# A change to a kernel

A Trainium2 kernel in raw Bass. Each change is traced through the code before it is run; then its result is given, and at the end why.

## The inputs

The reference program's inputs, by name, type and shape:

~~~text
x: float32 [12500, 256]
src: int32 [200000]
dst: int32 [200000]
L0_gnn_W_neigh: float32 [256, 256]
L0_gnn_W_self: float32 [256, 256]
L0_gnn_b_self: float32 [256]
L1_gnn_W0: float32 [256, 256]
L1_gnn_al0: float32 [4, 64]
L1_gnn_ar0: float32 [4, 64]
L1_gnn_b0: float32 [256]
L1_gnn_W1: float32 [256, 256]
L1_gnn_al1: float32 [4, 64]
L1_gnn_ar1: float32 [4, 64]
L1_gnn_b1: float32 [256]
~~~

## The kernel

This version passes the check below. Parts that the changes do not touch are left out, as marked.

~~~python
from contextlib import ExitStack
import concourse.bass as bass
from concourse import mybir
F32 = mybir.dt.float32
I32 = mybir.dt.int32
ACT = mybir.ActivationFunctionType
ALU = mybir.AluOpType
AX = mybir.AxisListType
P = 128
NODES, D, EDGES = 12500, 256, 200000
HEADS, HD = 4, 64
NT = -(-NODES // P)
# ... lines 13 to 26 left out
AW = HEADS * (HD + 1)
ROW = AW + 2 * HEADS
ACC_TILES = NT + 2
GROUP, HALF = 14, 7
NG = NT // GROUP
# ... lines 32 to 38 left out
def gnn_kernel(nc, x, src, dst, w_neigh, w_self, b_self,
               w0, al0, ar0, b0, w1, al1, ar1, b1, out):
    ctx = ExitStack()
    with ctx:
# ... lines 43 to 61 left out
        h0_tab = dram("h0_tab", (NPAD, D))
        z_tab = dram("z_tab", (NPAD, ROW))
        x1_tab = dram("x1_tab", (NPAD, D))
        hin_tab = dram("hin_tab", (NPAD, D))
# ... lines 66 to 71 left out
        acc = sb("acc", [P, ACC_TILES * AW])
# ... lines 73 to 83 left out
        before = sb("before", [P, P])
# ... lines 85 to 91 left out
        wsT = sb("wsT", [P, 2, D])
        wnT = sb("wnT", [P, 2, D])
        wz = [sb(f"wz{i}", [P, 2, D + 2 * HEADS]) for i in range(2)]
        attn = [sb(f"attn{i}", [P, 2, 2 * HEADS]) for i in range(2)]
        bias = [sb(f"bias{i}", [P, D]) for i in range(3)]
        soft = sb("soft", [P, 2 * SLOTS * D + D + 256])
# ... lines 98 to 129 left out
        self_x = soft[:, 0:SLOTS * D].rearrange("p (s d) -> p s d", s=SLOTS)
        self_h = soft[:, SLOTS * D:2 * SLOTS * D].rearrange("p (s d) -> p s d", s=SLOTS)
        self_hT = soft[:, 2 * SLOTS * D:2 * SLOTS * D + D]
        flat = slots[:, :, :, :].rearrange("p a b c -> p (a b c)")
        H = HALF * D
        in_a = flat[:, 0:2 * H].rearrange("p (s t d) -> p s t d", s=2, t=HALF)
        in_b = flat[:, 2 * H:4 * H].rearrange("p (s t d) -> p s t d", s=2, t=HALF)
        z_out = flat[:, 4 * H:4 * H + 2 * HALF * ROW].rearrange("p (s t d) -> p s t d", s=2, t=HALF)
        hot = onehot[:, :, :, :].rearrange("p a b c -> p (a b c)")
        lhs = hot[:, 0:1024].rearrange("p (s c) -> p s c", s=2)
        tmp_a = hot[:, 1024:1536].rearrange("p (s c) -> p s c", s=2)
        tmp_b = hot[:, 1536:2048].rearrange("p (s c) -> p s c", s=2)
        accf = acc[:, :]
        def loop(eng, start, end):
            return nc.Fori(start, end, engines=bass.OrderedEngineSet([eng.engine]), hint_back_edge=True)
        def acc_cols(tile, lo, n):
            return accf[:, bass.ds(tile * AW + lo, n)]
# ... lines 147 to 158 left out
        raw = [in_a[:, i, :, :].rearrange("p t d -> p (t d)")[:, 0:2 * D]
               .rearrange("p (c d) -> p c d", c=2) for i in range(2)]
        wT = in_b[:, 0, :, :].rearrange("p t d -> p (t d)")[:, 0:2 * D].rearrange("p (c d) -> p c d", c=2)
        lane_i = in_b[:, 1, 0, :].bitcast(I32)
        with nc.Block() as block:
# ... lines 164 to 182 left out
            def _(sp):
                n = 0
                for w, to in ((w_self, raw[0]), (w_neigh, raw[1]),
                              (w0, wz[0][:, :, 0:D]), (w1, wz[1][:, :, 0:D])):
                    sp.dma_start(to, w.rearrange("(c p) d -> p c d", p=P)).then_inc(s_wload, 16)
                    n += 16
                for i, b in enumerate((b_self, b0, b1)):
                    sp.dma_start(bias[i][:, :], b.unsqueeze(0).broadcast_to([P, D])).then_inc(s_wload, 16)
                    n += 16
                sp.wait_ge(s_wzero, 2)
                with nc.allow_non_contiguous_dma(reason="columns of the attention vectors, once"):
                    for i, pairs in enumerate(((al0, ar0), (al1, ar1))):
                        for j, a in enumerate(pairs):
                            for h in range(HEADS):
                                lo = (h % 2) * HD
                                c = j * HEADS + h
                                sp.dma_start(attn[i][lo:lo + HD, h // 2, c:c + 1],
# ... lines 200 to 207 left out
        with nc.Block() as block:
            @block.vector
            def _(dve):
                sq = ident[0:ROWS, 0:ROWS]
                nc.vector.tensor_reduce(out=tile_mask[:, :], in_=sq.rearrange("p (h t) -> p t h", h=HEADS),
                                        axis=AX.X, op=ALU.add)
                nc.vector.tensor_reduce(out=head_mask[:, :], in_=sq.rearrange("p (h t) -> p h t", h=HEADS),
                                        axis=AX.X, op=ALU.add)
# ... lines 216 to 219 left out
                for n, (kind, _, to) in enumerate(jobs):
# ... lines 221 to 223 left out
                    view = (to if kind == "T" else wT)[:, :, :]
                    nc.vector.tensor_copy(view.rearrange("p c d -> p (c d)"), ps_x[:, :]).then_inc(s_wc, 1)
                    if kind == "Z":
                        dve.wait_ge(s_wv, to + 1)
                        nc.vector.tensor_copy(wz[to][:, :, D:D + 2 * HEADS],
                                              ps_w[:, 0:16].rearrange("p (c a) -> p c a", c=2)).then_inc(s_mk, 1)
            @block.tensor
            def _(pe):
                for n, (kind, w, to) in enumerate(jobs):
                    if n:
                        pe.wait_ge(s_wc, n)
                    for a in range(2):
                        for b in range(2):
                            last = nc.tensor.transpose(ps_x[:, b * D + a * P:b * D + a * P + P],
                                                       w[:, a, b * P:b * P + P], ident[:, :])
                    last.then_inc(s_wt, 1)
                    if kind == "Z":
                        pe.wait_ge(s_wc, n + 1)
                        if to:
                            pe.wait_ge(s_mk, to)
                        for a in range(2):
                            for b in range(2):
                                last = nc.tensor.matmul(ps_w[:, a * 8:a * 8 + 8], wT[:, b, a * P:a * P + P],
                                                        attn[to][:, b, :], start=(b == 0), stop=(b == 1))
                        last.then_inc(s_wv, 1)
        cols = [0]
        def edge_buf(n, dt=F32):
            v = accf[0:NCH, cols[0]:cols[0] + n]
# ... lines 252 to 272 left out
        zero_view = accf[:, 16384:16384 + EPAD * HEADS // P]
        with nc.Block() as block:
# ... lines 275 to 283 left out
            def _(sp):
                sp.wait_ge(s_pad, 5)
                rows = bass.AP(tensor=dst.tensor, offset=CE - 1, ap=[[CE, whole - 1], [1, CE + 2]])
# ... lines 287 to 293 left out
                with nc.allow_non_contiguous_dma(reason="an edge per quad, once"):
                    sp.dma_start(d_last[0:whole, :], bass.AP(tensor=dst.tensor, offset=QE - 1,
                                                             ap=[[CE, whole], [QE, QUADS]])).then_inc(s_eload, 16)
                    sp.dma_start(d_last[whole:whole + 1, 0:rest // QE],
                                 bass.AP(tensor=dst.tensor, offset=whole * CE + QE - 1,
# ... lines 299 to 302 left out
        with nc.Block() as block:
            @block.vector
            def _(dve):
# ... lines 306 to 318 left out
                V.tensor_scalar(same_f, start_f[:, 0:CE], -1.0, 1.0, ALU.mult, ALU.add)
# ... lines 320 to 330 left out
        with nc.Block() as block:
# ... lines 332 to 364 left out
            def _(dve):
                V = nc.vector
                for j in range(2 * CT):
                    dve.wait_ge(s_eT, j + 1)
                    to, done = ((src_t, s_sT), (negrel, s_dT))[j % 2]
                    V.tensor_copy(to[:, :].rearrange("p (c t) -> p c t", t=CT)[:, :, j // 2],
# ... lines 371 to 380 left out
                V.tensor_scalar(rounds_i[:, :], old[0:1, 0:1], 1.0, None, ALU.add).then_inc(s_sp, 1)
# ... lines 382 to 392 left out
        def half_load(sp, tab, buf, g, half, done, rows_limit):
# ... lines 394 to 399 left out
            else:
                v = tab[bass.ds((g * 2 + half) * HALF * P, HALF * P), :]
                sp.dma_start(buf[:, half, :, :], v.rearrange("(t p) d -> p t d", p=P)).then_inc(done, 16)
        def store_rows(tab, g, half):
            return tab[bass.ds((g * 2 + half) * HALF * P, HALF * P), :].rearrange("(t p) d -> p t d", p=P)
# ... lines 405 to 412 left out
        with nc.Block() as block:
            @block.gpsimd
            def _(pool):
                pool.memset(in_a[:, :, :, :], 0.0).then_inc(s_xz, 1)
                pool.memset(accf, 0.0)
            @block.sync
            def _(sp):
# ... lines 420 to 422 left out
                def store(g, half):
                    sp.wait_ge(s_relu, g * GROUP + half * HALF + HALF)
                    sp.dma_start(store_rows(h0_tab, g, half), in_b[:, half, :, :]).then_inc(s_h0[half], 16)
                load(0, 0)
                load(0, 1)
                with loop(sp, 0, NG - 2) as g:
# ... lines 429 to 440 left out
            def _(dve):
# ... lines 442 to 458 left out
                with loop(dve, 1, NG - 1) as g:
# ... lines 460 to 464 left out
            def _(act):
                def half_relu(g, half, wait_store):
# ... lines 467 to 473 left out
                    for j in range(HALF):
                        nc.scalar.activation(in_b[:, half, j, :], in_a[:, half, j, :], ACT.Relu,
                                             bias=nbias[:, t0 + j:t0 + j + 1],
                                             scale=rstd[:, t0 + j:t0 + j + 1]).then_inc(s_relu, 1)
                for half in range(2):
                    half_relu(0, half, False)
                with loop(act, 1, NG) as g:
# ... lines 481 to 483 left out
        def aggregate(name, table, gat):
            width = ROW if gat else D
            cols_in = AW if gat else D + 1
# ... lines 487 to 507 left out
            with nc.Block() as block:
                @block.vector
                def _(dve):
                    if not gat:
                        nc.vector.memset(slots[:, :, :, D:D + 1], 1.0)
# ... lines 513 to 515 left out
            with nc.Fori(0, rounds) as rnd:
                with nc.Block() as block:
                    @block.sync
                    def _(sp):
                        n0 = sp.snap(rnd * NCH)
                        turn0 = [sp.snap(rnd * u) for u in USES]
                        def self_store(g, k):
                            n = SLOTS * g + k
                            sp.wait_ge(s["self_sum"], n0 + n + 1)
                            sp.dma_start(x1_tab[bass.ds(n * P, P), :], self_x[:, k, :]).then_inc(s["self_stored"][k], 16)
                        def self_load(g, k, peeled, last):
# ... lines 527 to 532 left out
                            else:
                                sp.dma_start(self_x[:, k, :], x[bass.ds(n * P, P), :]).then_inc(s["self_in"][k], 16)
                            sp.dma_start(self_h[:, k, :], h0_tab[bass.ds(n * P, P), :]).then_inc(s["self_in"][k], 16)
                        def load(g, k, peeled, last=False):
# ... lines 537 to 539 left out
                            sp.dma_start(idx[:, k, :], src_t[:, bass.ds(n * CT, CT)]).then_inc(s["idx"][k], 16)
                            if gat:
                                if not peeled:
                                    sp.wait_ge(s["weights"], n0 + n - (SLOTS - 1))
                                sp.dma_start(pen[:, k, :], pen_rows[bass.ds(n, 1), :, :, :]
                                             .rearrange("c h t p -> (c h t) p")).then_inc(s["tables"][k], 16)
                                sp.dma_start(er[:, k, :], er_rows[bass.ds(n, 1), :, :]
                                             .rearrange("c h (t p) -> (c h t) p", p=P)).then_inc(s["tables"][k], 16)
                                sp.dma_start(chain_pen[:, k, :], chain_tab[bass.ds(n, 1), :]
# ... lines 549 to 553 left out
                        with loop(sp, 1, ITER) as g:
# ... lines 555 to 565 left out
                    def _(pool):
                        turn0 = [pool.snap(rnd * u) for u in USES]
                        n0 = pool.snap(rnd * NCH)
                        def gather(g, k, peeled):
# ... lines 570 to 572 left out
                            for q in range(QUADS):
# ... lines 574 to 576 left out
                                for t in range(q * QT, q * QT + QT):
                                    pool.indirect_dma_start(
                                        slots[:, k, t, 0:width], None, table,
                                        bass.IndirectOffsetOnAxis(ap=idx[:, k, t:t + 1], axis=0),
# ... lines 581 to 583 left out
                        with loop(pool, 1, ITER) as g:
# ... lines 585 to 589 left out
                    def _(act):
                        n0 = act.snap(rnd * NCH)
                        def one_hot(g, k, q, free):
# ... lines 593 to 596 left out
                            for t in range(QT):
                                col = n * CT + q * QT + t
                                nc.scalar.activation(onehot[:, b, t, :], lanes[:, :], ACT.Abs,
                                                     bias=negrel[:, bass.ds(col, 1)]).then_inc(s["wz0"], 1)
                            act.wait_ge(s["wz0"], CT * (n0 + n) + q * QT + QT)
                            nc.scalar.activation(onehot[:, b, :, :], onehot[:, b, :, :], ACT.Relu,
                                                 bias=one_c[:, 0:1], scale=-1.0).then_inc(s["onehot"], 1)
                        def weigh(n):
                            act.wait_ge(s["arg"], n + 1)
                            act.wait_ge(s["old_arg"], n + 1)
                            nc.scalar.activation(wrow[:, :], wexp[:, :], ACT.Exp).then_inc(s["weights"], 1)
                        def self_copy(n, first):
# ... lines 609 to 611 left out
                            nc.scalar.activation(self_hT, ps_x[:, 0:D], ACT.Copy).then_inc(s["self_cp"], 1)
# ... lines 613 to 631 left out
                        with loop(act, 1, ITER) as g:
# ... lines 633 to 637 left out
                    def _(pe):
# ... lines 639 to 670 left out
                        def self_products(n, first):
# ... lines 672 to 674 left out
                            for c in range(2):
                                last = T.matmul(ps_w[:, 0:D], self_hT[:, c * P:c * P + P], wsT[:, c, :],
# ... lines 677 to 732 left out
                        with loop(pe, 1, ITER) as g:
# ... lines 734 to 738 left out
                    def _(dve):
# ... lines 740 to 742 left out
                        def add(g, k, q, first):
                            qn = QUADS * (n0 + SLOTS * g + k) + q
                            base = dve.value_load(base_row[0:1, bass.ds(QUADS * (SLOTS * g + k) + q, 1)],
# ... lines 746 to 751 left out
                            to = accf[:, bass.ds(base * AW, 2 * AW)].rearrange("p (w c) -> p w c", w=2)[:, :, 0:cols_in]
                            V.tensor_tensor(to, to, pair[q % 2][:, :, 0:cols_in], ALU.add).then_inc(s["added"], 1)
                        def self_bias(g, k, n):
                            dve.wait_ge(s["self_in"][k], 32 * (turn0[k] + g) + 32)
                            V.tensor_tensor(self_x[:, k, :], self_x[:, k, :], bias[0][:, :],
                                            ALU.add).then_inc(s["self_bias"], 1)
                        def self_sum(k, n):
                            dve.wait_ge(s["self_bias"], n + 1)
                            dve.wait_ge(s["self_mm"], n + 1)
                            V.tensor_tensor(self_x[:, k, :], self_x[:, k, :], ps_w[:, 0:D],
                                            ALU.add).then_inc(s["self_sum"], 1)
                        def scans(k, left, right, out_f, out_b, done_f, done_b):
                            V.tensor_tensor_scan(out_f[:, :], pen[:, k, 0:P], ps_x[0:ROWS, 0:P], left,
                                                 ALU.add, ALU.max).then_inc(s[done_f], 1)
                            V.tensor_tensor_scan(out_b[:, P - 1::-1], pen[:, k, P:0:-1], ps_x[0:ROWS, P - 1::-1], right,
                                                 ALU.add, ALU.max).then_inc(s[done_b], 1)
                        def pack_el(g, k, n):
                            dve.wait_ge(s["rows"][k], 16 * CT * g + 16 * CT)
                            V.tensor_copy(el_cols[:, :].rearrange("p (h t) -> p h t", h=HEADS),
                                          slots[:, k, :, AW:AW + HEADS].rearrange("p t h -> p h t")
# ... lines 772 to 782 left out
                        def carries(k, n, peeled=False):
# ... lines 784 to 787 left out
                            V.tensor_tensor_scan(carry[:, 2 * CT:CT:-1], chain_pen[:, k, 2 * CT - 1:CT - 1:-1],
                                                 ps_c[0:HEADS, 2 * CT - 1:CT - 1:-1], NEG,
                                                 ALU.add, ALU.max).then_inc(s["carry_bwd"], 1)
                            dve.wait_ge(s["carry_old"], n + 1)
                            V.tensor_tensor_scan(carry[:, 1:CT + 1], chain_pen[:, k, 0:CT], ps_c[0:HEADS, 0:CT],
                                                 carry[:, 0:1], ALU.add, ALU.max).then_inc(s["carry_fwd"], 1)
                        def exponents(k, n):
                            dve.wait_ge(s["carry_rows"], n + 1)
                            for side, done in ((0, "in_left"), (1, "in_right")):
                                V.tensor_tensor_reduce(out=scrap[:, side, :], in0=ps_c[0:ROWS, 64 + side * CT:64 + side * CT + CT],
                                                       in1=tile_mask[:, :], scale=1.0, scalar=0.0, op0=ALU.mult,
                                                       op1=ALU.add, accum_out=edge_in[:, side:side + 1]).then_inc(s[done], 1)
                            V.tensor_tensor(logit[:, 0, :], er[:, k, :], ps_x[0:ROWS, 0:P], ALU.add).then_inc(s["e"], 1)
# ... lines 801 to 803 left out
                            V.tensor_tensor(old[:, 0:1], edge_in[:, 0:1], er[:, k, 0:1], ALU.add).then_inc(s["old_e"], 1)
# ... lines 805 to 811 left out
                            V.tensor_tensor(logit[:, 1, :], scan_f[:, :], er[:, k, :], ALU.add).then_inc(s["e_max"], 1)
# ... lines 813 to 821 left out
                        def scale(k, q, n):
                            dve.wait_ge(s["w_cols"], n + 1)
                            v = slots[:, k, q * QT:(q + 1) * QT, 0:AW].rearrange("p t (h d) -> p t h d", h=HEADS)
                            w = ps_w[:, 0:ROWS].rearrange("p (h t) -> p t h", h=HEADS)[:, q * QT:(q + 1) * QT, :]
                            V.tensor_tensor(v, v, w.unsqueeze(3).broadcast_to([P, QT, HEADS, HD + 1]),
# ... lines 827 to 831 left out
                        def rescale_acc(g, k, n, peeled=False):
                            base = dve.value_load(base_row[0:1, bass.ds(QUADS * (SLOTS * g + k), 1)],
                                                  min_val=0, max_val=NT)
                            dve.wait_ge(s["r_cols"], n + 1)
                            V.tensor_scalar(rescale[:, :], ps_d[:, 0:HEADS], 1.0, None, ALU.add).then_inc(s["rescale"], 1)
# ... lines 837 to 839 left out
                            v = accf[:, bass.ds(base * AW, AW)].rearrange("p (h d) -> p h d", h=HEADS)
                            V.tensor_tensor(v, v, rescale[:, :].unsqueeze(2).broadcast_to([P, HEADS, HD + 1]),
                                            ALU.mult).then_inc(s["rescaled"], 1)
                        def chunk(g, k, more=True, first=False):
# ... lines 844 to 848 left out
                            add(g, k, 0, first)
# ... lines 850 to 852 left out
                            add(g, k, 1, first)
# ... lines 854 to 857 left out
                            add(g, k, 2, first)
                            if not gat:
                                self_sum(k, n)
                            if more:
                                scale(k1, 0, n + 1)
                                r_minus_1(n + 1)
                                scale(k1, 1, n + 1)
                            add(g, k, 3, first)
                            if more:
                                scale(k1, 2, n + 1)
                                scale(k1, 3, n + 1)
                                rescale_acc(g1, k1, n + 1)
                        if gat:
# ... lines 871 to 874 left out
                            for q in range(QUADS):
                                scale(0, q, n0)
# ... lines 877 to 880 left out
                        with loop(dve, 1, ITER) as g:
# ... lines 882 to 885 left out
                with nc.Block() as block:
                    @block.vector
                    def _(dve):
# ... lines 889 to 891 left out
                        V.tensor_scalar(lanes[:, :], lanes[:, :], float(WIN), None, ALU.add)
                        V.tensor_copy(row_f, base_row[:, :]).then_inc(b0_, 1)
                        dve.wait_ge(b0_, 3 * rnd + 1)
                        V.tensor_scalar(row_f, row_f, 2.0, float(NT), ALU.add, ALU.min).then_inc(b0_, 1)
# ... lines 896 to 918 left out
        pos_f = tmp_a[:, 0, 0:NT]
        tot_f = tmp_b[:, 0, 0:NT]
        cum_f = tmp_b[:, 1, 0:NT]
        zer_f = tmp_a[:, 1, 0:NT]
        with nc.Block() as block:
            @block.vector
            def _(dve):
# ... lines 926 to 932 left out
                then(V.tensor_copy(deg[:, :], accf.rearrange("p (t c) -> p t c", c=AW)[:, 0:NT, D]))
# ... lines 934 to 937 left out
                then(V.tensor_tensor_scan(cum_f, zer_f, tot_f, 0.0, ALU.add, ALU.add))
                then(V.tensor_tensor(cum_f, cum_f, tot_f, ALU.subtract))
                then(V.tensor_tensor(pos_f, cum_f, ps_x[:, 0:NT], ALU.add))
# ... lines 941 to 958 left out
        with nc.Block() as block:
            @block.sync
            def _(sp):
# ... lines 962 to 971 left out
                with loop(sp, 0, NG - 1) as g:
# ... lines 973 to 980 left out
            def _(dve):
                V = nc.vector
                def mean(g, j, first):
                    if not (first and j < 2):
                        dve.wait_ge(s_tr, g * GROUP + j - 1)
                    V.tensor_scalar(tmp_b[:, j % 2, :], acc_cols(g * GROUP + j, 0, D), deg_inv[:, bass.ds(g * GROUP + j, 1)], None, ALU.mult).then_inc(s_mean, 1)
                def finish(g, j):
# ... lines 988 to 990 left out
                    V.tensor_tensor(v, v, ps_w[:, 0:D] if j % 2 else ps_d[:, 0:D], ALU.add).then_inc(s_x1, 1)
                    dve.wait_ge(s_x1, t + 1)
                    V.bn_stats(stats[:, j, :], v).then_inc(s_st, 1)
                def aggregate_stats(g):
                    dve.wait_ge(s_st, g * GROUP + GROUP)
                    dve.sem_inc(dve_turn, 1)
                    for j in range(GROUP):
                        V.bn_aggr(mvg[:, j, :], stats[:, j, :]).then_inc(s_ag, 1)
                    dve.wait_ge(s_ag, g * GROUP + GROUP)
                    V.tensor_copy(mv[:, bass.ds(g * GROUP, GROUP), :], mvg[:, :, :]).then_inc(s_mv, 1)
                mean(0, 0, True)
                mean(0, 1, True)
                def group(g, first, last=False):
                    for j in range(GROUP):
                        if j == 0 or j == HALF:
                            dve.wait_ge(s_in[j // HALF], 16 * g + 16)
                        if not (last and j >= GROUP - 2):
                            mean(*((g, j + 2) if j + 2 < GROUP else (g + 1, j + 2 - GROUP)), False)
                        finish(g, j)
                    aggregate_stats(g)
                    dve.wait_ge(s_mv, g + 1)
                group(0, True)
                with loop(dve, 1, NG - 1) as g:
                    group(g, False)
                group(NG - 1, False, last=True)
            @block.tensor
            def _(pe):
                T = nc.tensor
                def transposes(g, j, first):
                    t = g * GROUP + j
                    pe.wait_ge(s_mean, t + 1)
                    if not (first and j < 2):
                        pe.wait_ge(s_cp, t - 1)
                    to = pair[j % 2][:, 0, :]
                    for c in range(2):
                        last = T.transpose(to[:, c * P:c * P + P], tmp_b[:, j % 2, c * P:c * P + P], ident[:, :])
                    last.then_inc(s_tr, 1)
                def products(g, j, first):
                    t = g * GROUP + j
                    pe.wait_ge(s_cp, t + 1)
                    if not (first and j < 2):
                        pe.wait_ge(s_x1, t - 1)
                    to = ps_w if j % 2 else ps_d
                    for c in range(2):
                        last = T.matmul(to[:, 0:D], lhs[:, j % 2, c * P:c * P + P], wnT[:, c, :],
                                        start=(c == 0), stop=(c == 1))
                    last.then_inc(s_mm, 1)
                def group(g, first, last=False):
                    for j in range(GROUP):
                        nxt = (g, j + 1) if j + 1 < GROUP else (g + 1, 0)
                        if not (last and j == GROUP - 1):
                            transposes(*nxt, first and j + 1 < GROUP)
                        products(g, j, first)
                transposes(0, 0, True)
                group(0, True)
                with loop(pe, 1, NG - 1) as g:
                    group(g, False)
                group(NG - 1, False, last=True)
            @block.scalar
            def _(act):
                def copies(g, first):
                    for j in range(GROUP):
                        t = g * GROUP + j
                        act.wait_ge(s_tr, t + 1)
                        if not (first and j < 2):
                            act.wait_ge(s_mm, t - 1)
                        nc.scalar.activation(lhs[:, j % 2, 0:D], pair[j % 2][:, 0, 0:D], ACT.Copy).then_inc(s_cp, 1)
                copies(0, True)
                with loop(act, 1, NG) as g:
                    copies(g, False)
        s_sq = sem("s_sq")
        with nc.Block() as block:
            @block.scalar
            def _(act):
                nc.scalar.activation(rstd[:, :], mv[:, :, 1], ACT.Sqrt, bias=eps_c[:, 0:1]).then_inc(s_sq, 1)
            @block.vector
            def _(dve):
                dve.wait_ge(s_sq, 1)
                nc.vector.reciprocal(rstd[:, :], rstd[:, :]).then_inc(s_sq, 1)
                dve.wait_ge(s_sq, 2)
                nc.vector.scalar_tensor_tensor(out=nbias[:, :], in0=mv[:, :, 0], scalar=-1.0, in1=rstd[:, :],
                                               op0=ALU.mult, op1=ALU.mult)
                nc.vector.memset(z_out, 1.0)
# ... lines 1074 to 1080 stand in the diff
            s_hout = [stage_sem(f"node_hout{i}") for i in range(2)]
# ... lines 1082 to 1087 stand in the diff
                return (g, j - 1) if j else (g - 1, GROUP - 1)
            def lhs_copy(eng, g, j, first):
                t = g * GROUP + j
                eng.wait_ge(s["tr"], t + 1)
                if not (first and j < 2):
                    eng.wait_ge(s["mm"], t - 1)
                to, of = lhs[:, j % 2, 0:D], pair[j % 2][:, 0, 0:D]
                (nc.vector.tensor_copy(to, of) if norm else
                 nc.scalar.activation(to, of, ACT.Copy)).then_inc(s["cp"], 1)
            if not norm:
                with nc.Block() as block:
                    @block.vector
                    def _(dve):
                        sums = accf.rearrange("p (t h d) -> p t h d", h=HEADS, d=HD + 1)[:, 0:NT, :, HD]
                        inv = w_inv[:, :].rearrange("p (t h) -> p t h", h=HEADS)
                        nc.vector.tensor_scalar(inv, sums, 1e-30, None, ALU.max).then_inc(s["den"], 1)
                        dve.wait_ge(s["den"], 1)
                        nc.vector.reciprocal(w_inv[:, :], w_inv[:, :])
            with nc.Block() as block:
                @block.sync
                def _(sp):
                    def load(g, half):
                        half_load(sp, x1_tab if norm else hin_tab, in_a, g, half, s_load[half], False)
                    def load_x1(g, half):
                        if final:
                            half_load(sp, x1_tab, in_b, g, half, s_x1l[half], False)
                    def store(g, half, last=False):
# ... lines 1115 to 1122 stand in the diff
                            sp.dma_start(store_rows(hin_tab, g, half), in_b[:, half, :, :]).then_inc(s_hout[half], 16)
                            sp.wait_ge(s["zel"], g * GROUP + half * HALF + HALF)
                            sp.wait_ge(s["z"], g * GROUP + half * HALF + HALF)
                            sp.dma_start(store_rows(z_tab, g, half), z_out[:, half, :, :]).then_inc(s_zout[half], 16)
                        elif not last:
                            sp.dma_start(store_rows(out, g, half), v).then_inc(s_hout[half], 16)
                            load_x1(g + 1, half)
                        elif half == 0:
                            sp.dma_start(store_rows(out, g, half), v).then_inc(s_hout[half], 16)
                        else:
                            full, n = (NT - HALF) * P, (HALF - 1) * P
                            sp.dma_start(out[full:full + n, :].rearrange("(t p) d -> p t d", p=P),
                                         v[:, 0:HALF - 1, :]).then_inc(s_hout[half], 16)
                            sp.dma_start(out[full + n:NODES, :], v[0:LAST_ROWS, HALF - 1, :]).then_inc(s_hout[half], 16)
                    for half in range(2):
                        load(0, half)
                        load_x1(0, half)
                    with loop(sp, 0, NG - 1) as g:
                        for half in range(2):
                            store(g, half)
                    store(NG - 1, 0, last=True)
                    store(NG - 1, 1, last=True)
                    sp.wait_ge(s_hout[0], 16 * NG)
                    sp.wait_ge(s_hout[1], 16 * NG + (16 if final else 0))
                    if not final:
                        sp.wait_ge(s_zout[0], 16 * NG)
                        sp.wait_ge(s_zout[1], 16 * NG)
                @block.scalar
                def _(act):
                    def tile(g, j, first):
                        t = g * GROUP + j
                        if norm:
                            if not first and j % HALF == 0:
                                act.wait_ge(s_hout[j // HALF], 16 * g)
                            if j % HALF == 0:
                                act.wait_ge(s_load[j // HALF], 16 * (g + 1))
# ... lines 1159 to 1167 stand in the diff
                        if not first:
                            act.wait_ge(s_zout[j // HALF], 16 * g)
                        zp = ps_w if j % 2 else ps_d
                        to = z_out[:, j // HALF, j % HALF, 0:AW].rearrange("p (h d) -> p h d", h=HEADS)[:, :, 0:HD]
                        nc.scalar.activation(to, zp[:, 0:D].rearrange("p (h d) -> p h d", h=HEADS),
                                             ACT.Copy).then_inc(s["z"], 1)
                    def group(g, first, last=False, second=False):
                        for j in range(GROUP):
                            if not final:
                                if not norm and not (last and j == GROUP - 1):
                                    lhs_copy(act, *next_tile(g, j), first and j + 1 < GROUP)
                                if not (first and j == 0):
                                    z_copy(*last_tile(g, j), first or (second and j == 0))
                            if not (last and j >= GROUP - ahead):
                                tile(*next_tile(g, j, ahead), first and j + ahead < GROUP)
                    for j in range(ahead):
                        tile(0, j, True)
                    if not norm and not final:
                        lhs_copy(act, 0, 0, True)
                    group(0, True)
                    group(1, False, second=True)
                    with loop(act, 2, NG - 1) as g:
                        group(g, False)
                    group(NG - 1, False, last=True)
                    if not final:
                        z_copy(NG - 1, GROUP - 1, False)
                @block.vector
                def _(dve):
                    V = nc.vector
# ... lines 1197 to 1211 stand in the diff
                        V.tensor_tensor(a, a, in_a[:, j // HALF, j % HALF, :], ALU.add).then_inc(s["res"], 1)
# ... lines 1213 to 1219 stand in the diff
                        dve.wait_ge(s["exp"], t + 1)
# ... lines 1221 to 1229 stand in the diff
                        dve.wait_ge(s["z"], t + 1)
                        if not first:
                            dve.wait_ge(s_zout[j // HALF], 16 * g)
                            if j % HALF == 0:
                                dve.wait_ge(s["scat"][j // HALF], 16 * HALF * g)
                        if j % HALF == 0:
                            V.tensor_copy(pos_stage[:, j:j + HALF],
                                          seg_pos[:, bass.ds(g * GROUP + j, HALF)]).then_inc(s["pos"], 1)
                        zp = ps_w if j % 2 else ps_d
                        V.tensor_copy(z_out[:, j // HALF, j % HALF, AW:ROW], zp[:, D:D + 2 * HEADS]).then_inc(s["zel"], 1)
                        V.tensor_copy(er_stage[:, j, :], zp[:, D + HEADS:D + 2 * HEADS]).then_inc(s["zer"], 1)
                    def group(g, first, last=False, second=False):
                        for j in range(GROUP):
# ... lines 1243 to 1268 stand in the diff
                        group(g, False)
                    group(NG - 1, False, last=True)
                    if not final:
                        tails(NG - 1, GROUP - 1, False)
                def add_bias(pool, g, half):
                    pool.wait_ge(s_load[half], 16 * (g + 1))
                    v = in_a[:, half, :, :]
                    pool.tensor_tensor(v, v, bias[2 if final else layer][:, :].unsqueeze(1)
                                       .broadcast_to([P, HALF, D]), ALU.add).then_inc(s["bias"], 1)
# ... lines 1278 to 1297 stand in the diff
                        T = nc.tensor
                        def transposes(g, j, first):
                            t = g * GROUP + j
                            pe.wait_ge(s["h"], t + 1)
                            if not (first and j < 2):
                                pe.wait_ge(s["cp"], t - 1)
                            for c in range(2):
                                last = T.transpose(pair[j % 2][:, 0, c * P:c * P + P],
                                                   in_b[:, j // HALF, j % HALF, c * P:c * P + P], ident[:, :])
                            last.then_inc(s["tr"], 1)
                        def products(g, j, first):
                            t = g * GROUP + j
                            pe.wait_ge(s["cp"], t + 1)
                            if not (first and j < 2):
                                pe.wait_ge(s["zer"], t - 1)
                            zp = ps_w if j % 2 else ps_d
                            for c in range(2):
                                last = T.matmul(zp[:, 0:D + 2 * HEADS], lhs[:, j % 2, c * P:c * P + P], z_w[:, c, :],
                                                start=(c == 0), stop=(c == 1))
                            last.then_inc(s["mm"], 1)
                        def group(g, first, last=False):
                            for j in range(GROUP):
                                if not (last and j == GROUP - 1):
                                    transposes(*next_tile(g, j), first and j + 1 < GROUP)
                                products(g, j, first)
                        transposes(0, 0, True)
                        group(0, True)
                        with loop(pe, 1, NG - 1) as g:
                            group(g, False)
                        group(NG - 1, False, last=True)
                    @block.gpsimd
                    def _(pool):
                        def scatter(g, half):
                            pool.wait_ge(s["pos"], 2 * g + half + 1)
                            pool.wait_ge(s["zer"], g * GROUP + half * HALF + HALF)
                            pool.sem_inc(pool_turn, 1)
                            for j in range(half * HALF, half * HALF + HALF):
                                pool.indirect_dma_start(
                                    er_start, bass.IndirectOffsetOnAxis(ap=pos_stage[:, j:j + 1], axis=0),
                                    er_stage[:, j, :], None, bounds_check=EPAD - 1,
                                    oob_is_err=False).then_inc(s["scat"][half], 16)
                        if not norm:
                            add_bias(pool, 0, 0)
                            add_bias(pool, 0, 1)
                        with loop(pool, 0, NG - 1) as g:
                            for half in range(2):
                                if not norm:
                                    add_bias(pool, g + 1, half)
                                scatter(g, half)
                        for half in range(2):
                            scatter(NG - 1, half)
                        for half in range(2):
                            pool.wait_ge(s["scat"][half], 16 * HALF * NG)
            clear_stage_sems()
        val = flat[0:NCH, 0:CE * HEADS]
        same = flat[0:NCH, CE * HEADS:CE * HEADS + CE]
        filled = [flat[0:NCH, CE * HEADS + CE:CE * HEADS + 2 * CE], hot[0:NCH, 0:CE]]
        def spread_er(name):
            cut = ACC_TILES // 3 * AW
            s_l = sem(f"{name}_load")
            s_g = sem(f"{name}_first")
            s_f = sem(f"{name}_filled")
            s_o = [sem(f"{name}_out{i}") for i in range(2)]
            with nc.Block() as block:
                @block.sync
                def _(sp):
                    sp.dma_start(val, er_start.rearrange("(c e) h -> c (e h)", e=CE)).then_inc(s_l, 16)
                    sp.dma_start(same, same_tab).then_inc(s_l, 16)
                    for h in range(HEADS):
                        sp.wait_ge(s_f, h + 1)
                        sp.dma_start(er_rows[:, h, :], filled[h % 2]).then_inc(s_o[h % 2], 16)
                    for i in range(2):
                        sp.wait_ge(s_o[i], 16 * HEADS // 2)
                @block.gpsimd
                def _(pool):
                    pool.indirect_dma_start(er_init[:, :], None, z_tab,
                                            bass.IndirectOffsetOnAxis(ap=first_dst[:, 0:1], axis=0)).then_inc(s_g, 16)
                    pool.memset(accf[:, cut:], 0.0)
                @block.vector
                def _(dve):
                    nc.vector.memset(accf[:, 0:cut], 0.0)
                    dve.wait_ge(s_l, 32)
                    dve.wait_ge(s_g, 16)
                    for h in range(HEADS):
                        if h >= 2:
                            dve.wait_ge(s_o[h % 2], 16)
                        nc.vector.tensor_tensor_scan(filled[h % 2], same, val[:, h:CE * HEADS:HEADS],
                                                     er_init[:, AW + HEADS + h:AW + HEADS + h + 1],
                                                     ALU.mult, ALU.add).then_inc(s_f, 1)
        back_count[0] = 2
        node_stage("norm", True, 0, False)
# ... lines 1389 to 1403 left out
def kernel(**inputs):
# ... lines 1405 to 1413 left out
    args.append(nc.dram_tensor("out", (NODES, D), F32, kind="ExternalOutput").ap())
# ... lines 1415 to 1417 left out
~~~

## The check

Each version is built for the chip and then run in the instruction-level simulator with its race detector on. The run must end, and the outputs must be finite and agree with the reference within bounds. A version can fail by a data race, a semaphore race, a deadlock, NaN or inf, wrong values, a read of memory that it has not written, or a refusal by the build. The simulator fills memory that was never written with NaN and refuses most reads of bytes that still belong to an earlier tile. The race detector takes semaphore waits and drains, with what follows from them, as order. Queue order serves between TensorE's matmuls and transposes, except in the row-tile case below; on another engine it does not order a compute instruction's write after an earlier compute instruction's read, whatever the distance. It also counts as data races, when nothing orders them, two engines on one PSUM bank and 32-partition quadrant, reads included; two matmuls from different row tiles of one tiling mode into one bank and quadrant; and two Pool instructions in which different Q7 cores both read or both write the same 16 partitions, the cores being counted from each operand's start partition. A wait on an engine's compute instruction covers its earlier compute instructions. Most reads of SBUF or PSUM bytes last written under another tensor's name are refused, padding included.

## Change 1, to the kernel above

~~~diff
--- before.py
+++ after.py
@@ -1074,7 +1074,7 @@
         def node_stage(name, norm, layer, final):
             s = {n: stage_sem(f"node_{n}") for n in
                  ("h", "tr", "cp", "mm", "z", "zel", "zer", "den", "rec", "div", "res", "bias", "neg", "exp",
-                  "elu", "pos", "with_x1")}
+                  "elu", "pos")}
             s["scat"] = [sem(f"{name}_scat{i}") for i in range(2)]
             s_load = [stage_sem(f"node_load{i}") for i in range(2)]
             s_x1l = [stage_sem(f"node_x1load{i}") for i in range(2)]
@@ -1082,6 +1082,10 @@
             s_zout = [stage_sem(f"node_zout{i}") for i in range(2)]
             z_w = None if final else wz[layer]
             ahead = 3
+            elu_ahead = ahead - 2 if final else ahead - 1
+            depth = HALF if final else 2
+            a_buf = flat[:, 4 * H:5 * H].rearrange("p (s c) -> p s c", s=HALF) if final else tmp_a
+            e_buf = flat[:, 5 * H:6 * H].rearrange("p (s c) -> p s c", s=HALF) if final else tmp_b
             def next_tile(g, j, n=1):
                 return (g, j + n) if j + n < GROUP else (g + 1, j + n - GROUP)
             def last_tile(g, j):
@@ -1115,8 +1119,7 @@
                         if not last:
                             sp.wait_ge(s["h"] if norm else s["res"], g * GROUP + half * HALF + HALF)
                             load(g + 1, half)
-                        sp.wait_ge(s["with_x1"] if final else s["h"],
-                                   2 * g + half + 1 if final else g * GROUP + half * HALF + HALF)
+                        sp.wait_ge(s["h"], g * GROUP + half * HALF + HALF)
                         v = accf[:, bass.ds((g * 2 + half) * HALF * AW, HALF * AW)]
                         v = v.rearrange("p (t c) -> p t c", c=AW)[:, :, 0:D]
                         if not final:
@@ -1159,9 +1162,16 @@
                             nc.scalar.activation(in_b[:, j // HALF, j % HALF, :],
                                                  in_a[:, j // HALF, j % HALF, :], ACT.Relu, bias=nbias[:, bass.ds(t, 1)],
                                                  scale=rstd[:, bass.ds(t, 1)]).then_inc(s["h"], 1)
+                        elif final:
+                            act.wait_ge(s["res"], t + 1)
+                            nc.scalar.activation(e_buf[:, j % depth, :], a_buf[:, j % depth, :], ACT.Relu,
+                                                 scale=-1.0).then_inc(s["neg"], 1)
+                            act.wait_ge(s["neg"], t + 1)
+                            nc.scalar.activation(e_buf[:, j % depth, :], e_buf[:, j % depth, :], ACT.Exp,
+                                                 scale=-1.0).then_inc(s["exp"], 1)
                         else:
                             act.wait_ge(s["neg"], t + 1)
-                            nc.scalar.activation(tmp_b[:, j % 2, :], tmp_b[:, j % 2, :], ACT.Exp).then_inc(s["exp"], 1)
+                            nc.scalar.activation(e_buf[:, j % 2, :], e_buf[:, j % 2, :], ACT.Exp).then_inc(s["exp"], 1)
                     def z_copy(g, j, first):
                         t = g * GROUP + j
                         act.wait_ge(s["mm"], t + 1)
@@ -1197,15 +1207,15 @@
                     def divided(g, j, first):
                         t = g * GROUP + j
                         v = acc_cols(t, 0, AW).rearrange("p (h d) -> p h d", h=HEADS)
-                        if not (first and j < 2):
-                            dve.wait_ge(s["elu"] if final else s["h"], t - 1)
-                        V.tensor_tensor(tmp_a[:, j % 2, :].rearrange("p (h d) -> p h d", h=HEADS), v[:, :, 0:HD],
+                        if not (first and j < depth):
+                            dve.wait_ge(s["elu"] if final else s["h"], t - depth + 1)
+                        V.tensor_tensor(a_buf[:, j % depth, :].rearrange("p (h d) -> p h d", h=HEADS), v[:, :, 0:HD],
                                         w_inv[:, bass.ds(t * HEADS, HEADS)].unsqueeze(2)
                                         .broadcast_to([P, HEADS, HD]),
                                         ALU.mult).then_inc(s["div"], 1)
                     def residual(g, j):
                         t = g * GROUP + j
-                        a = tmp_a[:, j % 2, :]
+                        a = a_buf[:, j % depth, :]
                         if j == 0 or j == HALF:
                             dve.wait_ge(s["bias"], 2 * g + j // HALF + 1)
                         dve.wait_ge(s["div"], t + 1)
@@ -1213,7 +1223,7 @@
                     def negative(g, j):
                         t = g * GROUP + j
                         dve.wait_ge(s["res"], t + 1)
-                        V.tensor_scalar(tmp_b[:, j % 2, :], tmp_a[:, j % 2, :], 0.0, None,
+                        V.tensor_scalar(e_buf[:, j % depth, :], a_buf[:, j % depth, :], 0.0, None,
                                         ALU.min).then_inc(s["neg"], 1)
                     def elu(g, j, first):
                         t = g * GROUP + j
@@ -1221,9 +1231,16 @@
                         if not final and not first and j % HALF == 0:
                             dve.wait_ge(s_hout[j // HALF], 16 * g)
                         to = acc_cols(t, 0, D) if final else in_b[:, j // HALF, j % HALF, :]
-                        V.scalar_tensor_tensor(out=to, in0=tmp_b[:, j % 2, :], scalar=-1.0,
-                                               in1=tmp_a[:, j % 2, :], op0=ALU.add,
+                        V.scalar_tensor_tensor(out=to, in0=e_buf[:, j % depth, :], scalar=-1.0,
+                                               in1=a_buf[:, j % depth, :], op0=ALU.add,
                                                op1=ALU.max).then_inc(s["elu"] if final else s["h"], 1)
+                    def with_x1(g, j):
+                        t = g * GROUP + j
+                        if j % HALF == 0:
+                            dve.wait_ge(s_x1l[j // HALF], 16 * (g + 1))
+                        dve.wait_ge(s["elu"], t + 1)
+                        to = acc_cols(t, 0, D)
+                        V.tensor_tensor(to, to, in_b[:, j // HALF, j % HALF, :], ALU.add).then_inc(s["h"], 1)
                     def tails(g, j, first):
                         t = g * GROUP + j
                         dve.wait_ge(s["mm"], t + 1)
@@ -1243,26 +1260,31 @@
                             if not norm:
                                 if not (last and j >= GROUP - ahead):
                                     divided(*next_tile(g, j, ahead), first and j + ahead < GROUP)
-                                if not (last and j >= GROUP - ahead + 1):
-                                    elu(*next_tile(g, j, ahead - 1), first and j + ahead - 1 < GROUP)
+                                if not (last and j >= GROUP - elu_ahead):
+                                    elu(*next_tile(g, j, elu_ahead), first and j + elu_ahead < GROUP)
                                 if not (last and j >= GROUP - ahead):
                                     residual(*next_tile(g, j, ahead))
+                                if final and not (last and j >= GROUP - elu_ahead):
+                                    with_x1(*next_tile(g, j, elu_ahead))
                             if not final:
                                 if norm and not (last and j == GROUP - 1):
                                     lhs_copy(dve, *next_tile(g, j), first and j + 1 < GROUP)
                                 if not (first and j == 0):
                                     tails(*last_tile(g, j), first or (second and j == 0))
-                            if not norm and not (last and j >= GROUP - ahead):
+                            if not norm and not final and not (last and j >= GROUP - ahead):
                                 negative(*next_tile(g, j, ahead))
                     if norm:
                         lhs_copy(dve, 0, 0, True)
                     else:
                         for j in range(ahead):
                             divided(0, j, True)
-                            if j:
-                                elu(0, j - 1, True)
                             residual(0, j)
-                            negative(0, j)
+                            if not final:
+                                negative(0, j)
+                        for j in range(elu_ahead):
+                            elu(0, j, True)
+                            if final:
+                                with_x1(0, j)
                     group(0, True)
                     group(1, False, second=True)
                     with loop(dve, 2, NG - 1) as g:
@@ -1278,20 +1300,9 @@
                 if final:
                     @block.gpsimd
                     def _(pool):
-                        def add_x1(g, half):
-                            pool.wait_ge(s["elu"], g * GROUP + half * HALF + HALF)
-                            pool.wait_ge(s_x1l[half], 16 * (g + 1))
-                            v = accf[:, bass.ds((g * 2 + half) * HALF * AW, HALF * AW)]
-                            v = v.rearrange("p (t c) -> p t c", c=AW)[:, :, 0:D]
-                            pool.tensor_tensor(v, v, in_b[:, half, :, :], ALU.add).then_inc(s["with_x1"], 1)
-                        add_bias(pool, 0, 0)
-                        add_bias(pool, 0, 1)
-                        with loop(pool, 0, NG - 1) as g:
+                        with loop(pool, 0, NG) as g:
                             for half in range(2):
-                                add_bias(pool, g + 1, half)
-                                add_x1(g, half)
-                        add_x1(NG - 1, 0)
-                        add_x1(NG - 1, 1)
+                                add_bias(pool, g, half)
                 if not final:
                     @block.tensor
                     def _(pe):
~~~

### Trace

1. The hunks in order.
 - Semaphores: `with_x1` leaves the `s` dictionary.
 - Constants: `elu_ahead` is 1 if final, else 2. `depth` is 7 if final, else 2. `a_buf`/`e_buf` are 7 slots of 256 columns in `flat` if final, else `tmp_a`/`tmp_b`.
 - SP `store`: the wait before the output is now always `s["h"]`, per tile.
 - ACT `tile`: a new final branch with Relu(-a), then Exp(-x); the other branch uses `e_buf`.
 - DVE `divided`, `residual`, `negative`, `elu`: indices go to `j % depth`, and the slot wait becomes `t - depth + 1`.
 - DVE `with_x1`: new; it adds `in_b` into `acc` and increments `s["h"]`.
 - DVE `group`: `elu_ahead` replaces `ahead - 1`, `with_x1` is added, `negative` is left out if final.
 - DVE prologue: `elu` moves out of the `j` loop into a loop after it.
 - Pool, final: only `add_bias`, in one loop 0..NG.

2. Semaphore removal. The uses of `s["with_x1"]` were SP's wait and Pool's `add_x1`; both go in this diff. In the final stage `s["h"]` was not incremented before (`elu` took `s["elu"]`) and now `with_x1` is its only writer, 98 increments. No reader of the removed name remains in the stage.

3. Space of the new buffers. H = 7*256 = 1792. `a_buf` is columns 7168 to 8960, `e_buf` 8960 to 10752. `z_out` already spans 4H to 4H + 14*268 = 7168 + 3752 = 10920 of the same `flat`, so both fit. `z_copy`, `tails` and SP's store of `z_out` run only under `not final`, so nothing in the final stage uses `z_out`; `in_a` and `in_b` end at 4H. Each slot is written by `divided` (a) or by ACT's Relu (e) before it is read, under the tensor behind `slots`. Rearranging 1792 columns into 7 by 256 is exact. Since GROUP = 14 = 2*7, `j % 7` equals `t % 7` across groups.

4. Final ACT branch, values. Relu with scale -1 gives max(-a, 0); Exp with scale -1 gives exp(min(a, 0)). `elu` then takes max(e - 1, a), which is ELU. Immediate scales on SBUF operands are within what the Trainium skill's ScalarE page gives for ACTIVATE. Exp reads what Relu just wrote on the same engine; `act.wait_ge(s["neg"], t + 1)` stands between, and ACT is the only incrementer of `neg` in this stage because `negative` is skipped.

5. Final slots. Does Relu of tile 7 overwrite e slot 0 while `elu(0)` reads it? Relu waits `res` >= 8. On DVE, `divided(7)` has waited `elu` >= 7-7+1 = 1 before `residual(7)`, so `elu(0)` is complete. Does `divided(7)` overwrite a slot 0 under ACT's Relu read? `elu(0)` waited `exp` >= 1, which follows that read. For t = 50 the wait is `elu` >= 44, and it has been issued: when `divided(50)` comes, the group is at tile 47 and `elu(47)` precedes it. Closed in both directions.

6. Final order on DVE. The prologue does divided and residual for 0, 1, 2; with depth 7 no slot wait is taken. Then come `elu(0)` and `with_x1(0)`. At tile t the loop issues divided(t+3), elu(t+1), residual(t+3), with_x1(t+1). `elu(t+1)` needs `exp` >= t+2, thus `res` >= t+2, and residual(t+2) was issued one step earlier. In the last group, `j >= 13` stops `elu` after tile 97. No cycle here.

7. Final SP and Pool. `store(g, half)` waits `res` for the half, loads `in_a` of g+1, waits `h` for the half, stores, then loads x1. For g=0, half 0: `h` >= 7 needs with_x1(6), issued at tile 5 after residual(8), whose bias for half 1 of group 0 was loaded at the start. For a middle case, residual(28) needs `bias` >= 5, hence load (2,0), issued in store(1,0) after `res` >= 21 and after store(0,1) has passed `h` >= 14. All lie earlier. `load_x1` overwrites `in_b` only after `h` covers the seven reads. Pool makes 14 bias increments, and residual asks for at most 2*6+1+1 = 14; each Pool add follows a load that waited `res`. The final stage closes.

8. The non-final, non-norm stage, DVE prologue. Here `depth` = 2, `elu_ahead` = 2, `ahead` = 3. The new code is:
 `for j in range(ahead): divided(0, j, True); residual(0, j); if not final: negative(0, j)`
 and only then `for j in range(elu_ahead): elu(0, j, True)`.
 By hand:
 - j=0: divided takes no slot wait (0 < 2); residual waits `bias` >= 1 and `div` >= 1; negative waits `res` >= 1.
 - j=1: the same, no slot wait.
 - j=2: `if not (first and j < depth)` holds because 2 < 2 is false, so `dve.wait_ge(s["h"], 2 - 2 + 1)`, that is `h` >= 1.

 Who can bring `h` to 1? ACT's `s["h"]` increment sits under `if norm`, so not in this stage. `with_x1` runs only if final. The remaining one is `elu`, `.then_inc(s["elu"] if final else s["h"], 1)`, on the same DVE stream, first issued after the whole prologue loop. Before the change, `if j: elu(0, j - 1, True)` issued `elu(0,0)` in trip j=1, ahead of `divided(0,2)`. Now the wait stands in front of its only source.

9. Could something release it? Stale `h` from an earlier stage would need the counter to survive; `clear_stage_sems()` ends each stage, and a surviving count would break every other wait on `h` as well. Its body is left out. The other engines do not help: ACT does the Exp for tiles 0 and 1, then waits `neg` >= 3; PE waits `h` >= 1; SP waits on `res` >= 7 in `store(0, 0)`; Pool reaches `scatter` and waits on `pos`. All stand still.

10. Is this stage run? The calls after `node_stage("norm", True, 0, False)` are left out. But the code for not norm and not final (`lhs_copy` on ACT, `wz[1]`) exists to produce z of the second layer, and `w1`, `al1`, `ar1` are kernel inputs. The stage is therefore reached after the first attention aggregation.

11. The norm stage takes neither path: its DVE prologue is `lhs_copy` alone, and `a_buf`/`e_buf` are only aliases there. Nothing in it fails earlier, and no operand in the diff looks illegal to build.

12. Weighing. The final stage, which the change aims at, holds together. The shared prologue does not: with depth 2 and three divided tiles, `divided(0,2)` waits for an `elu(0,0)` that follows it in its own queue. This is certain on every schedule and met before the final stage. The forecast is a hang in the middle node stage.

Verdict before the run: it deadlocks (chance of passing: 3 in 100).

### Result

The version deadlocked.

~~~text
DeadlockException: Deadlock detected!
simulate(): machine quiescent with 38 timeline(s) still parked — deadlock:
  core 0 I-10438: parked on SemWait { wait: SyncWait { sync_type: semaphore, id: 181, ant_name: Some("node_neg"), wait_mode: sem_ge_imm, wait_value: Some(3), wait_reg: None }, receive_overhead_ns: 8 }
  core 0 I-10939: parked on SemWait { wait: SyncWait { sync_type: semaphore, id: 169, ant_name: Some("node_h"), wait_mode: sem_ge_imm, wait_value: Some(1), wait_reg: None }, receive_overhead_ns: 7 }
[cut]
~~~

## Trying a fix

Step 8 found it. `node_neg` >= 3 is ACT waiting for tile 2's `negative`. `node_h` >= 1 fits both DVE's `divided(0, 2)` and PE's first transposes; the message, which is cut, names no engine. With two slots, `elu(0, 0)` must precede `divided(0, 2)`.

~~~diff
--- before.py
+++ after.py
@@ -1279,10 +1279,12 @@
                         for j in range(ahead):
                             divided(0, j, True)
+                            if j and not final:
+                                elu(0, j - 1, True)
                             residual(0, j)
                             if not final:
                                 negative(0, j)
-                        for j in range(elu_ahead):
-                            elu(0, j, True)
-                            if final:
+                        if final:
+                            for j in range(elu_ahead):
+                                elu(0, j, True)
                                 with_x1(0, j)
                     group(0, True)
~~~

In the middle stage `elu(0, 0)` again follows `negative(0, 0)` and precedes `divided(0, 2)`, so `h` reaches 1. `elu` still runs exactly twice before `group(0, True)`, which starts at tile 2. The final prologue keeps its order, with one `elu` and one `with_x1`. The remaining risk is a fault in the final stage that the hang hid; its seven slots, 98 `h` increments and 14 `bias` increments all recount correctly. Chance of passing: 91 in 100.

The patched version passed the check.

The pass confirms that the hang is gone and that the final stage, which the hang hid, holds in the simulator; the patched version was not run on a chip. The patch cures the fault by restoring the former order of both `elu` calls in the middle stage's prologue. It gives up only that part of the move. The final prologue keeps the change's order, and the printed lines show no other place to mend.

## Why change 1 failed

The rule comes from the code: one in-order queue cannot pass a wait whose count needs an increment that only it makes, and issues later. Before the change, `if j:` with `elu(0, j - 1, True)` protected these lines, since the increment stood ahead of tile 2's slot wait.

On a chip (not run) the same wait would never be met, because the Trainium skill's PSUM page calls the VectorE queue strict FIFO.

The trace in hindsight. Step 8 decided it, with "Now the wait stands in front of its only source".

Step 8 is inexact with "the same" for trip j=1: `residual(0, 1)` takes no `bias` wait, and its `div` wait and the `res` wait of `negative(0, 1)` are for 2. Both counts are reached, so the argument is not touched.

Step 9 is false about Pool: it does not reach `scatter`. In the first trip of its loop it calls `add_bias(pool, g + 1, half)` first, which waits `s_load[0]` >= 32, and SP issues that load only after `res` >= 7. Pool stands still all the same, so the verdict is not touched.

Step 7 says too much with "each Pool add follows a load that waited `res`": the two loads of group 0 are issued at the start without that wait, and nothing in the stage has read `in_a` before them.

Steps 9 and 10 leaned on left-out lines: the body of `clear_stage_sems()` and the later stage calls. The result settles both as far as needed, since a wait for `h` >= 1 stayed unmet and the stage was reached. The final-stage reasoning of steps 4 to 7 gets support from the patched version's pass, in the simulator only.

To carry over. When a software-pipeline prologue shared by several stages is reordered, run it by hand with each stage's buffer depth. Any slot wait taken inside the prologue needs its increment issued earlier in that same queue, or from another engine that can still move.
